# A change to a kernel

A Trainium2 kernel in Tile for eight cores. Each change is traced through the code before it is run; then its result is given, and at the end why.

## The inputs

From the reference program:

~~~python
kernel_name = 'mk_xattn_seq_d2_seqx_r4_41b850'
~~~

The reference program's inputs, by name, type and shape, before any split over the cores:

~~~text
x: bfloat16 [8, 512, 256]
ctx_1024: bfloat16 [8, 1024, 256]
L0_xattn_W_qkv: bfloat16 [768, 256]
L0_xattn_b_qkv: bfloat16 [768]
L0_xattn_W_o: bfloat16 [256, 256]
L0_xattn_b_o: bfloat16 [256]
L0_xattn_ln_gamma: bfloat16 [256]
L0_xattn_ln_beta: bfloat16 [256]
L1_xattn_Wq: bfloat16 [256, 256]
L1_xattn_bq: bfloat16 [256]
L1_xattn_Wk: bfloat16 [256, 256]
L1_xattn_bk: bfloat16 [256]
L1_xattn_Wv: bfloat16 [256, 256]
L1_xattn_bv: bfloat16 [256]
L1_xattn_Wo: bfloat16 [256, 256]
L1_xattn_bo: bfloat16 [256]
L1_xattn_ln_gamma: bfloat16 [256]
L1_xattn_ln_beta: bfloat16 [256]
~~~

## The kernel

This version passes the check below.

~~~python
import concourse.bass as bass
from concourse import mybir
BF = mybir.dt.bfloat16
F32 = mybir.dt.float32
I32 = mybir.dt.int32
ALU = mybir.AluOpType
ACTF = mybir.ActivationFunctionType
AX = mybir.AxisListType
ET = mybir.EngineType
ALL8 = ("core_a", "core_b", "hbm")
GROUPS = [list(range(8))]
TWO_ONES = 1.003662109375
def input_shard_spec():
    return {"x": (ALL8, None, None), "ctx_1024": (ALL8, None, None)}
def kernel(tc, ins, outs):
    from contextlib import ExitStack
    import struct
    nc = tc.nc
    P = 128
    NQT, NKT, QB = 4, 8, 256
    two_ones = struct.unpack("<f", struct.pack("<I", 0x3F803F80))[0]
    V, A, G, T, S = nc.vector, nc.scalar, nc.gpsimd, nc.tensor, nc.sync
    with ExitStack() as es:
        const = es.enter_context(tc.tile_pool(name="const", bufs=1))
        work = es.enter_context(tc.tile_pool(name="work", bufs=2))
        pp = es.enter_context(tc.tile_pool(name="pp", bufs=6))
        psS = es.enter_context(tc.tile_pool(name="psS", bufs=2, space=bass.MemoryType.PSUM))
        psM = es.enter_context(tc.tile_pool(name="psM", bufs=2, space=bass.MemoryType.PSUM))
        es.enter_context(tc.manual_schedule(engines={ET.PE, ET.Activation, ET.DVE, ET.SP}))
        ct = lambda shape, dt, name: const.tile(shape, dt, name=name)
        wt = lambda shape, dt, name: work.tile(shape, dt, name=name, tag=name)
        wqkv = [ct([P, 2, 256], BF, f"wqkv{i}") for i in range(3)]
        wsrc = ins["L0_xattn_W_qkv"][:, :].rearrange("(t p) c -> p t c", p=P)
        ctx = [ct([P, 4, 256], BF, f"ctx{i}") for i in range(2)]
        csrc = ins["ctx_1024"][0, :, :].rearrange("(p t) c -> p t c", p=P)
        xs = [ct([P, 2, 256], BF, f"xs{i}") for i in range(2)]
        xsrc = ins["x"][0, :, :].rearrange("(p t) c -> p t c", p=P)
        S.dma_start(out=ctx[0][:], in_=csrc[:, 0:4, :])
        A.dma_start(out=wqkv[1][:], in_=wsrc[:, 2:4, :])
        S.dma_start(out=xs[0][:], in_=xsrc[:, 0:2, :])
        A.dma_start(out=wqkv[0][:], in_=wsrc[:, 0:2, :])
        S.dma_start(out=ctx[1][:], in_=csrc[:, 4:8, :])
        A.dma_start(out=wqkv[2][:], in_=wsrc[:, 4:6, :])
        A.preload_act_table_set("natural_log_exp_and_others")
        ident = ct([P, P], BF, "ident")
        G.memset(ident[:], 1.0)
        G.affine_select(out=ident[:], in_=ident[:], compare_op=ALU.is_equal, fill=0.0, base=0,
                        pattern=[[-1, P]], channel_multiplier=1)
        u32 = lambda ap: ap.bitcast(F32)
        brow = ct([32, P], BF, "brow")
        G.memset(u32(brow[:]), 0.0)
        bqkv = ins["L0_xattn_b_qkv"]
        csplit = lambda ap: ap.rearrange("(c p) -> c p", p=P)
        def padded_bias(row, src):
            d = brow[row:row + 4, :]
            s = src.rearrange("(a j e d) -> a e j d", a=2, j=4, e=2)
            for a in range(2):
                for e in range(2):
                    r = row + 2 * a + e
                    G.dma_start(out=brow[r:r + 1, :].rearrange("o (j e d) -> o j e d", e=2, d=16)[:, :, e, :], in_=s[a:a + 1, e, :, :])
        padded_bias(0, bqkv[0:256])
        G.dma_start(out=brow[8:10, :], in_=csplit(bqkv[256:512]))
        wqT = [ct([P, 2, 2, 2, 4, 2, 16], BF, f"wqT{l}") for l in range(2)]
        G.memset(u32(wqT[0][:].rearrange("p c a e j f d -> p (c a e j f d)")), 0.0)
        vaug = [[ct([P, 16, 32], BF, f"vaug{l}_{k}") for k in range(NKT)] for l in range(2)]
        for k in range(NKT):
            G.memset(u32(vaug[0][k][:])[:, :, 8:16], two_ones)
        padded_bias(4, ins["L1_xattn_bq"][:])
        G.dma_start(out=brow[10:12, :], in_=csplit(ins["L1_xattn_bk"][:]))
        G.dma_start(out=brow[16:18, :], in_=csplit(ins["L1_xattn_ln_gamma"][:]))
        G.dma_start(out=brow[18:20, :], in_=csplit(ins["L1_xattn_ln_beta"][:]))
        G.dma_start(out=brow[20:22, :], in_=csplit(bqkv[512:768]))
        G.dma_start(out=brow[22:24, :], in_=csplit(ins["L1_xattn_bv"][:]))
        S.dma_start(out=xs[1][:], in_=xsrc[:, 2:4, :])
        wo = [ct([P, 2, 256], BF, f"wo{l}") for l in range(2)]
        S.dma_start(out=wo[0][:], in_=ins["L0_xattn_W_o"][:, :].rearrange("(t p) c -> p t c", p=P))
        w1 = {"Wo": wo[1]}
        for n in ("Wk", "Wv", "Wq"):
            w1[n] = ct([P, 2, 256], BF, "w1" + n)
        for n in ("Wk", "Wv", "Wq", "Wo"):
            S.dma_start(out=w1[n][:], in_=ins["L1_xattn_" + n][:, :].rearrange("(t p) c -> p t c", p=P))
        bc = {}
        for n, key in (("bo0", "L0_xattn_b_o"), ("g0", "L0_xattn_ln_gamma"), ("b0", "L0_xattn_ln_beta"), ("bo1", "L1_xattn_bo")):
            bc[n] = ct([P, 256], BF, "bc_" + n)
            S.dma_start(out=bc[n][:], in_=ins[key][:].partition_broadcast(P))
        ones = ct([P, P], F32, "ones")
        G.memset(ones[:], 1.0)
        G.memset(u32(wqT[1][:].rearrange("p c a e j f d -> p (c a e j f d)")), 0.0)
        wop = [ct([P, 2, 4, 4, 32], BF, f"wop{l}") for l in range(2)]
        for l in range(2):
            G.memset(u32(wop[l][:].rearrange("p o g j e -> p (o g j e)")), 0.0)
        for k in range(NKT):
            G.memset(u32(vaug[1][k][:])[:, :, 8:16], two_ones)
        biasT = ct([P, 32], F32, "biasT")
        def copy(out, in_, eng):
            A.copy(out, in_) if eng is A else eng.tensor_copy(out, in_)
        ctxT = [ct([P, 2, 512], BF, f"ctxT{i}") for i in range(2)]
        xT = [ct([P, 2, QB], BF, f"xT{i}") for i in range(2)]
        kT = [[ct([P, 1024], BF, f"kT{l}_{a}") for a in range(2)] for l in range(2)]
        qT = [[[ct([P, QB], BF, f"qT{l}_{b}_{g}") for g in range(4)] for b in range(2)] for l in range(2)]
        def mtile(n, dt):
            return psM.tile([P, n], dt, name="mt", tag="m")
        def stile(n, dt):
            return psS.tile([P, n], dt, name="st_", tag="s")
        def t_ctx(i, c, eng, alloc=mtile):
            ps = alloc(512, BF)
            for k in range(4):
                T.transpose(ps[:, k * P:(k + 1) * P], ctx[i][:, k, c * P:(c + 1) * P], ident[:])
            copy(ctxT[i][:, c, :], ps[:], eng)
        def t_x(i, eng, alloc=mtile):
            ps = alloc(512, BF)
            for c in range(2):
                for k in range(2):
                    T.transpose(ps[:, (2 * c + k) * P:(2 * c + k + 1) * P], xs[i][:, k, c * P:(c + 1) * P], ident[:])
            copy(xT[i][:].rearrange("p c q -> p (c q)"), ps[:], eng)
        def t_w(src, dst, eng, alloc=mtile):
            ps = alloc(512, BF)
            for c in range(2):
                for o in range(2):
                    T.transpose(ps[:, (2 * c + o) * P:(2 * c + o + 1) * P], src[:, o, c * P:(c + 1) * P], ident[:])
            copy(dst[:].rearrange("p c o -> p (c o)"), ps[:], eng)
        def t_wq(src, dst, engs, alloc=mtile):
            ps = alloc(512, BF)
            for c in range(2):
                for o in range(2):
                    T.transpose(ps[:, (2 * c + o) * P:(2 * c + o + 1) * P], src[:, o, c * P:(c + 1) * P], ident[:])
            v = ps[:].rearrange("p (n j e d) -> p n j e d", n=4, j=4, e=2)
            for e in range(2):
                d = dst[:].rearrange("p c a e j f d -> p (c a) e j f d")
                copy(d[:, :, e, :, e, :], v[:, :, :, e, :], engs[e])
        def evac(out, ps, scale, b, eng):
            if eng is A:
                A.activation(out, ps, ACTF.Identity, bias=b, scale=(1.0 if scale is None else scale))
            elif scale is None:
                V.tensor_scalar(out, ps, b, None, ALU.add)
            else:
                V.tensor_scalar(out, ps, scale, b, ALU.mult, ALU.add)
        def proj_k(l, a, h, w, scale, bcol, eng, alloc=mtile):
            ps = alloc(512, F32)
            for c in range(2):
                T.matmul(ps[:], w[:, c, a * P:(a + 1) * P], ctxT[h][:, c, :], start=(c == 0), stop=(c == 1))
            evac(kT[l][a][:, h * 512:(h + 1) * 512], ps[:], scale, biasT[:, bcol + a:bcol + a + 1], eng)
        def proj_q(l, b, g, srcT, scale, bcol, eng, alloc=mtile):
            ps = alloc(QB, F32)
            for c in range(2):
                T.matmul(ps[:], wqT[l][:, c, g // 2, g % 2].rearrange("p j f d -> p (j f d)"), srcT[:, c, :],
                         start=(c == 0), stop=(c == 1))
            evac(qT[l][b][g][:], ps[:], scale, biasT[:, bcol + g:bcol + g + 1], eng)
        def proj_v(l, kt, w, scale, eng, alloc=mtile):
            ps = alloc(256, F32)
            i = kt // 4
            for c in range(2):
                T.matmul(ps[:], ctxT[i][:, c, (kt % 4) * P:(kt % 4 + 1) * P], w[:, c, :], start=(c == 0), stop=(c == 1))
            o = vaug[l][kt][:, :, 0:16]
            v = ps[:].rearrange("p (h d) -> p h d", d=16)
            if scale is None:
                copy(o, v, eng)
            else:
                V.tensor_scalar(o, v, scale, None, ALU.mult)
        units = [(l, b, g, kp, j) for l in range(2) for b in range(2) for g in range(4) for kp in range(4) for j in range(4)]
        sizes = [3] * 84 + [2, 2]
        steps, p0 = [], 0
        for n in sizes:
            steps.append(list(range(p0, p0 + n)))
            p0 += n
        S_t, P_t, acc, onT = {}, {}, {}, {}
        where = {}
        def scores(s):
            st = psS.tile([P, 3, 2, QB], F32, name="st", tag="s")
            S_t[s] = st
            for kk in range(2):
                for i, u in enumerate(steps[s]):
                    l, b, g, kp, j = units[u]
                    kt = kp * 2 + kk
                    T.matmul(st[:, i, kk, :], kT[l][g // 2][32 * j:32 * j + 32, kt * P:(kt + 1) * P],
                             qT[l][b][g][32 * j:32 * j + 32, :], start=True, stop=True)
        def expo(s):
            n = len(steps[s])
            pt = pp.tile([P, 3, 2, QB], BF, name="pt", tag="pt")
            A.activation(pt[:, 0:n], S_t[s][:, 0:n], ACTF.Exp, scale=0.25)
            for i, u in enumerate(steps[s]):
                where[u] = (pt, i)
        def norm(l, b, g):
            a = acc[(l, b, g)]
            t1 = wt([P, QB // 32, 32], F32, "t1")
            V.transpose(t1[:].rearrange("p b e -> p (b e)"), a[:])
            rec = wt([P, QB // 32, 1], F32, "rec")
            V.reciprocal(rec[:], t1[:, :, 16:17])
            t2 = wt([P, QB // 32, 32], BF, "t2")
            V.tensor_tensor(t2[:], t1[:], rec[:].to_broadcast([P, QB // 32, 32]), ALU.mult)
            V.transpose(onT[(l, b)][:, g, :], t2[:].rearrange("p b e -> p (b e)"))
        def pv(us):
            fin = []
            for u in us:
                l, b, g, kp, j = units[u]
                if kp == 0 and j == 0:
                    if g == 0:
                        onT[(l, b)] = ct([P, 4, QB], BF, f"onT{l}_{b}")
                    acc[(l, b, g)] = mtile(QB, F32)
                if kp == 3 and j == 3:
                    fin.append((l, b, g))
            for kk in range(2):
                for u in us:
                    l, b, g, kp, j = units[u]
                    pt, i = where[u]
                    kt = kp * 2 + kk
                    h = (g // 2) * 8 + 2 * j + g % 2
                    T.matmul(acc[(l, b, g)][32 * j:32 * j + 32, :], vaug[l][kt][:, h, :], pt[:, i, kk, :],
                             start=(kt == 0), stop=(kt == NKT - 1))
            for f in fin:
                norm(*f)
        def out_proj(o, w, t):
            ps = mtile(256, F32)
            for g in range(4):
                T.matmul(ps[:], o[:, g, t * P:(t + 1) * P], w[:, g, :], start=(g == 0), stop=(g == 3))
            return ps
        woT = [ct([P, 4, 256], BF, f"woT{l}") for l in range(2)]
        woTp = [ct([P, 2, 256], BF, f"woTp{l}") for l in range(2)]
        bof = [ct([P, 256], F32, f"bof{l}") for l in range(2)]
        def wo_pad(l, src):
            for o in range(2):
                for a in range(2):
                    G.tensor_copy(wop[l][:, o, 2 * a:2 * a + 2, :, 0:16].rearrange("p e j d -> p j e d"),
                                  src[:, o, a * P:(a + 1) * P].rearrange("p (j e d) -> p j e d", e=2, d=16))
        def t_wo(l, gs, eng):
            ps = mtile(512, BF)
            for k, g in enumerate(gs):
                for o in range(2):
                    T.transpose(ps[:, (2 * k + o) * P:(2 * k + o + 1) * P], wop[l][:, o, g].rearrange("p j e -> p (j e)"), ident[:])
            copy(woT[l][:, gs[0]:gs[0] + 2, :].rearrange("p g o -> p (g o)"), ps[:], eng)
        bvl = [ct([P, 2, P], BF, f"bvl{l}") for l in range(2)]
        def bo_fold(l, scale, bcast):
            ps = mtile(256, F32)
            for c in range(2):
                V.tensor_copy(bvl[l][:, c, :], biasT[:, 20 + 2 * l + c:21 + 2 * l + c].to_broadcast([P, P]))
            for c in range(2):
                T.matmul(ps[:], bvl[l][:, c, :], woTp[l][:, c, :], start=(c == 0), stop=(c == 1))
            if scale is None:
                V.tensor_tensor(bof[l][:], ps[:], bcast[:], ALU.add)
            else:
                V.scalar_tensor_tensor(bof[l][:], ps[:], scale, bcast[:], ALU.mult, ALU.add)
        xb0 = [ct([P, 256], F32, f"xb0_{t}") for t in range(NQT)]
        xb1 = [ct([P, 256], F32, f"xb1_{t}") for t in range(NQT)]
        gam, tern = {}, {}
        def quant(n):
            part = ct([P, 1], F32, "part" + n)
            V.tensor_reduce(part[:], w1[n][:].rearrange("p t c -> p (t c)"), AX.X, ALU.add, apply_absolute_value=True)
            ps = mtile(1, F32)
            T.matmul(ps[:], ones[:], part[:], start=True, stop=True)
            gm = ct([P, 1], F32, "gam" + n)
            V.tensor_scalar(gm[:], ps[:], 1.0 / 65536, None, ALU.mult)
            thr = ct([P, 2], F32, "thr" + n)
            V.tensor_scalar(thr[:, 0:1], gm[:], 1e-5, 0.5, ALU.add, ALU.mult)
            V.tensor_scalar(thr[:, 1:2], gm[:], 1e-5, -0.5, ALU.add, ALU.mult)
            lt = wt([P, 2, 256], BF, "lt")
            V.tensor_scalar(lt[:], w1[n][:], thr[:, 1:2], None, ALU.is_lt)
            tr = ct([P, 2, 256], BF, "tern" + n)
            fl = lambda t: t[:].rearrange("p t c -> p (t c)")
            V.scalar_tensor_tensor(fl(tr), fl(w1[n]), thr[:, 0:1], fl(lt), ALU.is_gt, ALU.subtract)
            gam[n], tern[n] = gm, tr
        def rstd(var, name):
            v = wt([P, 2, 1], F32, name + "v")
            V.tensor_scalar(v[:], var, 1e-5, None, ALU.add)
            y = wt([P, 2, 1], F32, name + "y")
            V.tensor_scalar(y[:].bitcast(I32), v[:].bitcast(I32), -0.5, float(0x5F3759DF), ALU.mult, ALU.add)
            for _ in range(3):
                a = wt([P, 2, 1], F32, name + "a")
                V.tensor_tensor(a[:], y[:], y[:], ALU.mult)
                V.tensor_tensor(a[:], a[:], v[:], ALU.mult)
                V.tensor_scalar(a[:], a[:], -0.5, 1.5, ALU.mult, ALU.add)
                y2 = wt([P, 2, 1], F32, name + "z")
                V.tensor_tensor(y2[:], y[:], a[:], ALU.mult)
                y = y2
            return y
        mid = {}
        def mid0(b):
            o, mv, zs = onT[(0, b)], wt([P, 2, 2], F32, "mv"), []
            for tt in range(2):
                ps = out_proj(o, woT[0], tt)
                z = wt([P, 256], F32, f"z{tt}")
                V.tensor_tensor(z[:], ps[:], xb0[2 * b + tt][:], ALU.add)
                st = wt([P, 6], F32, "st6")
                V.bn_stats(st[:], z[:])
                V.bn_aggr(mv[:, tt, :], st[:])
                zs.append(z)
            r0 = rstd(mv[:, :, 1:2], "r0")
            mid[b] = (zs, mv, r0)
        def mid1(b):
            zs, mv, r0 = mid[b]
            mv1, x1s = wt([P, 2, 2], F32, "mv1"), []
            for tt in range(2):
                x1 = wt([P, 256], F32, f"x1{tt}")
                V.tensor_scalar(x1[:], zs[tt][:], mv[:, tt, 0:1], r0[:, tt, :], ALU.subtract, ALU.mult)
                V.tensor_tensor(x1[:], x1[:], bc["g0"][:], ALU.mult)
                V.tensor_tensor(x1[:], x1[:], bc["b0"][:], ALU.add)
                st = wt([P, 6], F32, "st7")
                V.bn_stats(st[:], x1[:])
                V.bn_aggr(mv1[:, tt, :], st[:])
                x1s.append(x1)
            r1 = rstd(mv1[:, :, 1:2], "r1")
            xns = []
            for tt in range(2):
                xn = wt([P, 256], BF, f"xn{tt}")
                V.tensor_scalar(xn[:], x1s[tt][:], mv1[:, tt, 0:1], r1[:, tt, :], ALU.subtract, ALU.mult)
                xns.append(xn)
                G.tensor_tensor(xb1[2 * b + tt][:], x1s[tt][:], bof[1][:], ALU.add)
            mid[b] = xns
        def mid2(b):
            xns = mid[b]
            xnT = wt([P, 2, QB], BF, "xnT")
            for c in range(2):
                ps = mtile(QB, BF)
                for tt in range(2):
                    T.transpose(ps[:, tt * P:(tt + 1) * P], xns[tt][:, c * P:(c + 1) * P], ident[:])
                V.tensor_scalar(xnT[:, c, :], ps[:], biasT[:, 16 + c:17 + c], biasT[:, 18 + c:19 + c], ALU.mult, ALU.add)
            mid[b] = xnT
        outv = outs[0][:, :, :].rearrange("r (p t) c -> p r t c", p=P)
        def finish(b):
            y = ct([P, 512], BF, f"y{b}")
            for tt in range(2):
                ps = out_proj(onT[(1, b)], woT[1], tt)
                V.scalar_tensor_tensor(y[:, tt * 256:(tt + 1) * 256], ps[:], gam["Wo"][:], xb1[2 * b + tt][:], ALU.mult, ALU.add)
            every = ct([P, 8, 512], BF, f"every{b}")
            with tc.collective(replica_groups=GROUPS, shared_outs=[every[:]], sems=1) as cc:
                (recv,) = cc.sems
                cc.remote_dma_broadcast_einops(every[:], y[:], remote_sem=recv, repeat="R p f -> S p R f")
                cc.wait_inc(recv, 16, acquire=[every[:]])
            for r0 in range(0, 8, 4):
                S.dma_start(out=outv[:, r0:r0 + 4, b * 2:b * 2 + 2, :],
                            in_=every[:, r0:r0 + 4, :].rearrange("p r (t c) -> p r t c", c=256))
        wkT = [ct([P, 2, 256], BF, f"wkT{l}") for l in range(2)]
        wvT = [ct([P, 2, 256], BF, f"wvT{l}") for l in range(2)]
        t_ctx(0, 0, V, stile)
        t_ctx(0, 1, A, stile)
        t_w(wqkv[1], wkT[0], V)
        t_x(0, A)
        bps = mtile(32, BF)
        T.transpose(bps[:], brow[:], ident[0:32, 0:32])
        V.tensor_copy(biasT[:], bps[:])
        t_wq(wqkv[0], wqT[0], [V, A])
        proj_k(0, 0, 0, wkT[0], None, 8, V, stile)
        proj_q(0, 0, 0, xT[0], None, 0, A, stile)
        scores(0)
        t_ctx(1, 0, V)
        t_ctx(1, 1, A)
        t_w(wqkv[2], wvT[0], V)
        scores(1)
        proj_k(0, 0, 1, wkT[0], None, 8, A)
        bg = {}
        def at(m, *fs):
            bg.setdefault(m, []).extend(fs)
        F = lambda f, *a: (lambda: f(*a))
        vf = lambda l, kt, w, sc: F(proj_v, l, kt, w, sc, V)
        at(0, *[vf(0, kt, wvT[0], None) for kt in range(4)], None)
        at(1, vf(0, 4, wvT[0], None), vf(0, 5, wvT[0], None), F(proj_q, 0, 0, 1, xT[0], None, 0, V), None)
        at(2, vf(0, 6, wvT[0], None), vf(0, 7, wvT[0], None), None, F(proj_q, 0, 0, 2, xT[0], None, 0, V), F(proj_k, 0, 1, 0, wkT[0], None, 8, V))
        at(3, F(proj_k, 0, 1, 1, wkT[0], None, 8, V), F(proj_q, 0, 0, 3, xT[0], None, 0, V))
        at(4, F(t_x, 1, V), F(t_w, wo[0], woTp[0], V))
        at(5, F(proj_q, 0, 1, 0, xT[1], None, 0, V), F(proj_q, 0, 1, 1, xT[1], None, 0, V), F(wo_pad, 0, wo[0]))
        at(6, F(proj_q, 0, 1, 2, xT[1], None, 0, V), F(proj_q, 0, 1, 3, xT[1], None, 0, V))
        at(7, F(t_wo, 0, [0, 1], V), F(t_wo, 0, [2, 3], V))
        def xb():
            bo_fold(0, None, bc["bo0"])
            for t in range(NQT):
                G.tensor_tensor(xb0[t][:], xs[t // 2][:, t % 2, :], bof[0][:], ALU.add)
        at(8, xb, F(quant, "Wk"))
        at(9, lambda: t_w(tern["Wk"], wkT[1], V), F(quant, "Wv"))
        at(10, lambda: t_w(tern["Wv"], wvT[1], V))
        at(11, F(quant, "Wq"))
        at(12, F(mid0, 0))
        at(13, lambda: t_wq(tern["Wq"], wqT[1], [V, V]), F(quant, "Wo"), lambda: wo_pad(1, tern["Wo"]))
        def bo1():
            t_w(tern["Wo"], woTp[1], V)
            bo_fold(1, gam["Wo"][:], bc["bo1"])
        k1 = lambda a, h: (lambda: proj_k(1, a, h, wkT[1], gam["Wk"][:], 10, V))
        v1 = lambda kt: (lambda: proj_v(1, kt, wvT[1], gam["Wv"][:], V))
        q1 = lambda b, g: (lambda: proj_q(1, b, g, mid[b], gam["Wq"][:], 4, V))
        at(14, bo1, F(mid1, 0))
        at(15, k1(0, 0), k1(0, 1))
        at(16, F(mid2, 0), v1(0))
        at(17, q1(0, 0), v1(1), v1(2))
        at(18, v1(3), v1(4), v1(5))
        at(19, v1(6), v1(7), q1(0, 1))
        at(20, k1(1, 0), k1(1, 1))
        at(21, q1(0, 2), q1(0, 3))
        at(23, F(mid0, 1))
        at(24, F(mid1, 1), F(t_wo, 1, [0, 1], V), F(t_wo, 1, [2, 3], V))
        at(26, F(mid2, 1))
        at(27, q1(1, 0), q1(1, 1))
        at(28, q1(1, 2), q1(1, 3))
        at(34, F(finish, 0))
        ns = len(steps)
        for m in range(0, ns // 2):
            expo(2 * m)
            if 2 * m + 2 < ns:
                scores(2 * m + 2)
            fs = bg.get(m, [])
            h = fs.index(None) if None in fs else (len(fs) + 1) // 2
            fs = [f for f in fs if f is not None]
            for f in fs[:h]:
                f()
            expo(2 * m + 1)
            if 2 * m + 3 < ns:
                scores(2 * m + 3)
            pv(steps[2 * m] + steps[2 * m + 1])
            for f in fs[h:]:
                f()
        finish(1)
~~~

## The check

Each version is built for the chip and then run in the instruction-level simulator with its race detector on. The run must end, and the outputs must be finite and agree with the reference within bounds. A version can fail by a data race, a semaphore race, a deadlock, NaN or inf, wrong values, a read of memory that it has not written, or a refusal by the build. The simulator fills memory that was never written with NaN and refuses most reads of bytes that still belong to an earlier tile. Tile gives a tile its slot at its first write; tiles of one tag take their slots in the order in which the code first writes them, while other ready work may be reordered; a deadlock over slots is found when the kernel is built.

## Change 1, to the kernel above

~~~diff
--- before.py
+++ after.py
@@ -9,7 +9,6 @@
 ET = mybir.EngineType
 ALL8 = ("core_a", "core_b", "hbm")
 GROUPS = [list(range(8))]
-TWO_ONES = 1.003662109375
 def input_shard_spec():
     return {"x": (ALL8, None, None), "ctx_1024": (ALL8, None, None)}
 def kernel(tc, ins, outs):
@@ -23,9 +22,10 @@
     with ExitStack() as es:
         const = es.enter_context(tc.tile_pool(name="const", bufs=1))
         work = es.enter_context(tc.tile_pool(name="work", bufs=2))
-        pp = es.enter_context(tc.tile_pool(name="pp", bufs=6))
+        pp = es.enter_context(tc.tile_pool(name="pp", bufs=12))
         psS = es.enter_context(tc.tile_pool(name="psS", bufs=2, space=bass.MemoryType.PSUM))
-        psM = es.enter_context(tc.tile_pool(name="psM", bufs=2, space=bass.MemoryType.PSUM))
+        psA = es.enter_context(tc.tile_pool(name="psA", bufs=1, space=bass.MemoryType.PSUM))
+        psM = es.enter_context(tc.tile_pool(name="psM", bufs=1, space=bass.MemoryType.PSUM))
         es.enter_context(tc.manual_schedule(engines={ET.PE, ET.Activation, ET.DVE, ET.SP}))
         ct = lambda shape, dt, name: const.tile(shape, dt, name=name)
         wt = lambda shape, dt, name: work.tile(shape, dt, name=name, tag=name)
@@ -35,43 +35,31 @@
         csrc = ins["ctx_1024"][0, :, :].rearrange("(p t) c -> p t c", p=P)
         xs = [ct([P, 2, 256], BF, f"xs{i}") for i in range(2)]
         xsrc = ins["x"][0, :, :].rearrange("(p t) c -> p t c", p=P)
+        bqkv = ins["L0_xattn_b_qkv"]
+        csplit = lambda ap: ap.rearrange("(c p) -> c p", p=P)
+        brow0 = ct([6, P], BF, "brow0")
         S.dma_start(out=ctx[0][:], in_=csrc[:, 0:4, :])
         A.dma_start(out=wqkv[1][:], in_=wsrc[:, 2:4, :])
         S.dma_start(out=xs[0][:], in_=xsrc[:, 0:2, :])
         A.dma_start(out=wqkv[0][:], in_=wsrc[:, 0:2, :])
-        S.dma_start(out=ctx[1][:], in_=csrc[:, 4:8, :])
-        A.dma_start(out=wqkv[2][:], in_=wsrc[:, 4:6, :])
+        S.dma_start(out=brow0[:], in_=csplit(bqkv[:]))
+        A.dma_start(out=ctx[1][:], in_=csrc[:, 4:8, :])
+        S.dma_start(out=wqkv[2][:], in_=wsrc[:, 4:6, :])
         A.preload_act_table_set("natural_log_exp_and_others")
+        S.dma_start(out=xs[1][:], in_=xsrc[:, 2:4, :])
+        u32 = lambda ap: ap.bitcast(F32)
         ident = ct([P, P], BF, "ident")
-        G.memset(ident[:], 1.0)
+        G.memset(u32(ident[:]), two_ones)
         G.affine_select(out=ident[:], in_=ident[:], compare_op=ALU.is_equal, fill=0.0, base=0,
                         pattern=[[-1, P]], channel_multiplier=1)
-        u32 = lambda ap: ap.bitcast(F32)
-        brow = ct([32, P], BF, "brow")
-        G.memset(u32(brow[:]), 0.0)
-        bqkv = ins["L0_xattn_b_qkv"]
-        csplit = lambda ap: ap.rearrange("(c p) -> c p", p=P)
-        def padded_bias(row, src):
-            d = brow[row:row + 4, :]
-            s = src.rearrange("(a j e d) -> a e j d", a=2, j=4, e=2)
-            for a in range(2):
-                for e in range(2):
-                    r = row + 2 * a + e
-                    G.dma_start(out=brow[r:r + 1, :].rearrange("o (j e d) -> o j e d", e=2, d=16)[:, :, e, :], in_=s[a:a + 1, e, :, :])
-        padded_bias(0, bqkv[0:256])
-        G.dma_start(out=brow[8:10, :], in_=csplit(bqkv[256:512]))
         wqT = [ct([P, 2, 2, 2, 4, 2, 16], BF, f"wqT{l}") for l in range(2)]
-        G.memset(u32(wqT[0][:].rearrange("p c a e j f d -> p (c a e j f d)")), 0.0)
+        V.memset(u32(wqT[0][:].rearrange("p c a e j f d -> p (c a e j f d)")), 0.0)
         vaug = [[ct([P, 16, 32], BF, f"vaug{l}_{k}") for k in range(NKT)] for l in range(2)]
         for k in range(NKT):
             G.memset(u32(vaug[0][k][:])[:, :, 8:16], two_ones)
-        padded_bias(4, ins["L1_xattn_bq"][:])
-        G.dma_start(out=brow[10:12, :], in_=csplit(ins["L1_xattn_bk"][:]))
-        G.dma_start(out=brow[16:18, :], in_=csplit(ins["L1_xattn_ln_gamma"][:]))
-        G.dma_start(out=brow[18:20, :], in_=csplit(ins["L1_xattn_ln_beta"][:]))
-        G.dma_start(out=brow[20:22, :], in_=csplit(bqkv[512:768]))
-        G.dma_start(out=brow[22:24, :], in_=csplit(ins["L1_xattn_bv"][:]))
-        S.dma_start(out=xs[1][:], in_=xsrc[:, 2:4, :])
+        brow1 = ct([10, P], BF, "brow1")
+        for k, n in enumerate(("bq", "bk", "ln_gamma", "ln_beta", "bv")):
+            G.dma_start(out=brow1[2 * k:2 * k + 2, :], in_=csplit(ins["L1_xattn_" + n][:]))
         wo = [ct([P, 2, 256], BF, f"wo{l}") for l in range(2)]
         S.dma_start(out=wo[0][:], in_=ins["L0_xattn_W_o"][:, :].rearrange("(t p) c -> p t c", p=P))
         w1 = {"Wo": wo[1]}
@@ -91,15 +79,33 @@
             G.memset(u32(wop[l][:].rearrange("p o g j e -> p (o g j e)")), 0.0)
         for k in range(NKT):
             G.memset(u32(vaug[1][k][:])[:, :, 8:16], two_ones)
-        biasT = ct([P, 32], F32, "biasT")
+        bT0 = ct([P, 6], F32, "bT0")
+        bT1 = ct([P, 10], F32, "bT1")
+        qb = [ct([P, 2, 2], F32, f"qb{l}") for l in range(2)]
+        emask = ct([P, 2], F32, "emask")
+        def bias_cols(l):
+            src, n, dst = ((brow0, 6, bT0), (brow1, 10, bT1))[l]
+            ps = mtile(n, BF)
+            T.transpose(ps[:], src[:], ident[0:n, 0:n])
+            V.tensor_copy(dst[:], ps[:])
+            V.tensor_tensor(qb[l][:], dst[:, 0:2].unsqueeze(2).to_broadcast([P, 2, 2]),
+                            emask[:].unsqueeze(1).to_broadcast([P, 2, 2]), ALU.mult)
         def copy(out, in_, eng):
             A.copy(out, in_) if eng is A else eng.tensor_copy(out, in_)
         ctxT = [ct([P, 2, 512], BF, f"ctxT{i}") for i in range(2)]
         xT = [ct([P, 2, QB], BF, f"xT{i}") for i in range(2)]
         kT = [[ct([P, 1024], BF, f"kT{l}_{a}") for a in range(2)] for l in range(2)]
         qT = [[[ct([P, QB], BF, f"qT{l}_{b}_{g}") for g in range(4)] for b in range(2)] for l in range(2)]
+        halves = {k: (pool.tile([P, 2, 256], F32, name="ps" + k), [0]) for k, pool in (("a", psA), ("m", psM))}
+        def half(k, n, dt):
+            t, turn = halves[k]
+            h = t[:, turn[0], :]
+            turn[0] ^= 1
+            return (h if dt == F32 else h.bitcast(dt))[:, 0:n]
         def mtile(n, dt):
-            return psM.tile([P, n], dt, name="mt", tag="m")
+            return half("m", n, dt)
+        def atile(n, dt):
+            return half("a", n, dt)
         def stile(n, dt):
             return psS.tile([P, n], dt, name="st_", tag="s")
         def t_ctx(i, c, eng, alloc=mtile):
@@ -119,15 +125,21 @@
                 for o in range(2):
                     T.transpose(ps[:, (2 * c + o) * P:(2 * c + o + 1) * P], src[:, o, c * P:(c + 1) * P], ident[:])
             copy(dst[:].rearrange("p c o -> p (c o)"), ps[:], eng)
-        def t_wq(src, dst, engs, alloc=mtile):
-            ps = alloc(512, BF)
-            for c in range(2):
-                for o in range(2):
-                    T.transpose(ps[:, (2 * c + o) * P:(2 * c + o + 1) * P], src[:, o, c * P:(c + 1) * P], ident[:])
-            v = ps[:].rearrange("p (n j e d) -> p n j e d", n=4, j=4, e=2)
+        def t_wq(src, dst, engs, halves=(0, 1), alloc=mtile):
+            n = len(halves)
+            ps = alloc(256 * n, BF)
+            for c in range(2):
+                for k, o in enumerate(halves):
+                    T.transpose(ps[:, (n * c + k) * P:(n * c + k + 1) * P], src[:, o, c * P:(c + 1) * P], ident[:])
+            v = ps[:].rearrange("p (c n j e d) -> p c n j e d", c=2, n=n, j=4, e=2)
             for e in range(2):
-                d = dst[:].rearrange("p c a e j f d -> p (c a) e j f d")
-                copy(d[:, :, e, :, e, :], v[:, :, :, e, :], engs[e])
+                for k, o in enumerate(halves):
+                    copy(dst[:, :, o, e, :, e, :], v[:, :, k, :, e, :], engs[e])
+        def t_wh(src, dst, o, eng, alloc=mtile):
+            ps = alloc(256, BF)
+            for c in range(2):
+                T.transpose(ps[:, c * P:(c + 1) * P], src[:, o, c * P:(c + 1) * P], ident[:])
+            copy(dst[:, :, o * P:(o + 1) * P], ps[:].rearrange("p (c o) -> p c o", c=2), eng)
         def evac(out, ps, scale, b, eng):
             if eng is A:
                 A.activation(out, ps, ACTF.Identity, bias=b, scale=(1.0 if scale is None else scale))
@@ -135,17 +147,18 @@
                 V.tensor_scalar(out, ps, b, None, ALU.add)
             else:
                 V.tensor_scalar(out, ps, scale, b, ALU.mult, ALU.add)
-        def proj_k(l, a, h, w, scale, bcol, eng, alloc=mtile):
-            ps = alloc(512, F32)
-            for c in range(2):
-                T.matmul(ps[:], w[:, c, a * P:(a + 1) * P], ctxT[h][:, c, :], start=(c == 0), stop=(c == 1))
-            evac(kT[l][a][:, h * 512:(h + 1) * 512], ps[:], scale, biasT[:, bcol + a:bcol + a + 1], eng)
-        def proj_q(l, b, g, srcT, scale, bcol, eng, alloc=mtile):
+        def proj_k(l, a, lo, n, w, scale, eng, alloc=mtile):
+            ps = alloc(n, F32)
+            h, r = lo // 512, lo % 512
+            for c in range(2):
+                T.matmul(ps[:], w[:, c, a * P:(a + 1) * P], ctxT[h][:, c, r:r + n], start=(c == 0), stop=(c == 1))
+            evac(kT[l][a][:, lo:lo + n], ps[:], scale, (bT0, bT1)[l][:, 2 + a:3 + a], eng)
+        def proj_q(l, b, g, srcT, scale, eng, alloc=mtile):
             ps = alloc(QB, F32)
             for c in range(2):
                 T.matmul(ps[:], wqT[l][:, c, g // 2, g % 2].rearrange("p j f d -> p (j f d)"), srcT[:, c, :],
                          start=(c == 0), stop=(c == 1))
-            evac(qT[l][b][g][:], ps[:], scale, biasT[:, bcol + g:bcol + g + 1], eng)
+            evac(qT[l][b][g][:], ps[:], scale, qb[l][:, g // 2, g % 2:g % 2 + 1], eng)
         def proj_v(l, kt, w, scale, eng, alloc=mtile):
             ps = alloc(256, F32)
             i = kt // 4
@@ -157,7 +170,11 @@
                 copy(o, v, eng)
             else:
                 V.tensor_scalar(o, v, scale, None, ALU.mult)
-        units = [(l, b, g, kp, j) for l in range(2) for b in range(2) for g in range(4) for kp in range(4) for j in range(4)]
+        plain = [(g, kp) for g in range(4) for kp in range(4)]
+        first = [(g, kp) for h in range(2) for g in range(2) for kp in (2 * h, 2 * h + 1)] + plain[8:]
+        units = [(l, b, g, kp, j) for l in range(2) for b in range(2) for g, kp in (plain if l or b else first) for j in range(4)]
+        pvord = list(range(0, 8)) + list(range(16, 24)) + list(range(8, 16)) + list(range(24, len(units)))
+        stepof = {}
         sizes = [3] * 84 + [2, 2]
         steps, p0 = [], 0
         for n in sizes:
@@ -194,13 +211,14 @@
             for u in us:
                 l, b, g, kp, j = units[u]
                 if kp == 0 and j == 0:
-                    if g == 0:
+                    if (l, b) not in onT:
                         onT[(l, b)] = ct([P, 4, QB], BF, f"onT{l}_{b}")
-                    acc[(l, b, g)] = mtile(QB, F32)
+                    acc[(l, b, g)] = atile(QB, F32)
                 if kp == 3 and j == 3:
                     fin.append((l, b, g))
-            for kk in range(2):
-                for u in us:
+            todo = [(gr, kk, u) for gr in sorted({units[u][:3] for u in us}) for kk in range(2) for u in us if units[u][:3] == gr]
+            if True:
+                for _, kk, u in todo:
                     l, b, g, kp, j = units[u]
                     pt, i = where[u]
                     kt = kp * 2 + kk
@@ -232,7 +250,7 @@
         def bo_fold(l, scale, bcast):
             ps = mtile(256, F32)
             for c in range(2):
-                V.tensor_copy(bvl[l][:, c, :], biasT[:, 20 + 2 * l + c:21 + 2 * l + c].to_broadcast([P, P]))
+                V.tensor_copy(bvl[l][:, c, :], (bT0[:, 4 + c:5 + c], bT1[:, 8 + c:9 + c])[l].to_broadcast([P, P]))
             for c in range(2):
                 T.matmul(ps[:], bvl[l][:, c, :], woTp[l][:, c, :], start=(c == 0), stop=(c == 1))
             if scale is None:
@@ -253,7 +271,7 @@
             V.tensor_scalar(thr[:, 0:1], gm[:], 1e-5, 0.5, ALU.add, ALU.mult)
             V.tensor_scalar(thr[:, 1:2], gm[:], 1e-5, -0.5, ALU.add, ALU.mult)
             lt = wt([P, 2, 256], BF, "lt")
-            V.tensor_scalar(lt[:], w1[n][:], thr[:, 1:2], None, ALU.is_lt)
+            G.tensor_scalar(lt[:], w1[n][:], thr[:, 1:2], None, ALU.is_lt)
             tr = ct([P, 2, 256], BF, "tern" + n)
             fl = lambda t: t[:].rearrange("p t c -> p (t c)")
             V.scalar_tensor_tensor(fl(tr), fl(w1[n]), thr[:, 0:1], fl(lt), ALU.is_gt, ALU.subtract)
@@ -273,18 +291,19 @@
                 y = y2
             return y
         mid = {}
-        def mid0(b):
-            o, mv, zs = onT[(0, b)], wt([P, 2, 2], F32, "mv"), []
-            for tt in range(2):
-                ps = out_proj(o, woT[0], tt)
-                z = wt([P, 256], F32, f"z{tt}")
-                V.tensor_tensor(z[:], ps[:], xb0[2 * b + tt][:], ALU.add)
-                st = wt([P, 6], F32, "st6")
-                V.bn_stats(st[:], z[:])
-                V.bn_aggr(mv[:, tt, :], st[:])
-                zs.append(z)
-            r0 = rstd(mv[:, :, 1:2], "r0")
-            mid[b] = (zs, mv, r0)
+        def mid0(b, tt):
+            if tt == 0:
+                mid[b] = ([], wt([P, 2, 2], F32, "mv"), None)
+            zs, mv, _ = mid[b]
+            ps = out_proj(onT[(0, b)], woT[0], tt)
+            z = wt([P, 256], F32, f"z{tt}")
+            V.tensor_tensor(z[:], ps[:], xb0[2 * b + tt][:], ALU.add)
+            st = wt([P, 6], F32, "st6")
+            V.bn_stats(st[:], z[:])
+            V.bn_aggr(mv[:, tt, :], st[:])
+            zs.append(z)
+            if tt == 1:
+                mid[b] = (zs, mv, rstd(mv[:, :, 1:2], "r0"))
         def mid1(b):
             zs, mv, r0 = mid[b]
             mv1, x1s = wt([P, 2, 2], F32, "mv1"), []
@@ -312,7 +331,7 @@
                 ps = mtile(QB, BF)
                 for tt in range(2):
                     T.transpose(ps[:, tt * P:(tt + 1) * P], xns[tt][:, c * P:(c + 1) * P], ident[:])
-                V.tensor_scalar(xnT[:, c, :], ps[:], biasT[:, 16 + c:17 + c], biasT[:, 18 + c:19 + c], ALU.mult, ALU.add)
+                V.tensor_scalar(xnT[:, c, :], ps[:], bT1[:, 4 + c:5 + c], bT1[:, 6 + c:7 + c], ALU.mult, ALU.add)
             mid[b] = xnT
         outv = outs[0][:, :, :].rearrange("r (p t) c -> p r t c", p=P)
         def finish(b):
@@ -330,79 +349,97 @@
                             in_=every[:, r0:r0 + 4, :].rearrange("p r (t c) -> p r t c", c=256))
         wkT = [ct([P, 2, 256], BF, f"wkT{l}") for l in range(2)]
         wvT = [ct([P, 2, 256], BF, f"wvT{l}") for l in range(2)]
+        V.tensor_reduce(emask[:], ident[:].rearrange("p (j e d) -> p e j d", j=4, e=2), AX.XY, ALU.add)
         t_ctx(0, 0, V, stile)
-        t_ctx(0, 1, A, stile)
-        t_w(wqkv[1], wkT[0], V)
-        t_x(0, A)
-        bps = mtile(32, BF)
-        T.transpose(bps[:], brow[:], ident[0:32, 0:32])
-        V.tensor_copy(biasT[:], bps[:])
-        t_wq(wqkv[0], wqT[0], [V, A])
-        proj_k(0, 0, 0, wkT[0], None, 8, V, stile)
-        proj_q(0, 0, 0, xT[0], None, 0, A, stile)
+        t_ctx(0, 1, A, mtile)
+        t_wh(wqkv[1], wkT[0], 0, V, mtile)
+        t_x(0, A, atile)
+        t_wq(wqkv[0], wqT[0], [V, A], (0,), atile)
+        bias_cols(0)
+        proj_k(0, 0, 0, 512, wkT[0], None, A, stile)
+        proj_q(0, 0, 0, xT[0], None, V, mtile)
         scores(0)
-        t_ctx(1, 0, V)
-        t_ctx(1, 1, A)
-        t_w(wqkv[2], wvT[0], V)
+        proj_q(0, 0, 1, xT[0], None, V, mtile)
         scores(1)
-        proj_k(0, 0, 1, wkT[0], None, 8, A)
-        bg = {}
-        def at(m, *fs):
-            bg.setdefault(m, []).extend(fs)
         F = lambda f, *a: (lambda: f(*a))
-        vf = lambda l, kt, w, sc: F(proj_v, l, kt, w, sc, V)
-        at(0, *[vf(0, kt, wvT[0], None) for kt in range(4)], None)
-        at(1, vf(0, 4, wvT[0], None), vf(0, 5, wvT[0], None), F(proj_q, 0, 0, 1, xT[0], None, 0, V), None)
-        at(2, vf(0, 6, wvT[0], None), vf(0, 7, wvT[0], None), None, F(proj_q, 0, 0, 2, xT[0], None, 0, V), F(proj_k, 0, 1, 0, wkT[0], None, 8, V))
-        at(3, F(proj_k, 0, 1, 1, wkT[0], None, 8, V), F(proj_q, 0, 0, 3, xT[0], None, 0, V))
-        at(4, F(t_x, 1, V), F(t_w, wo[0], woTp[0], V))
-        at(5, F(proj_q, 0, 1, 0, xT[1], None, 0, V), F(proj_q, 0, 1, 1, xT[1], None, 0, V), F(wo_pad, 0, wo[0]))
-        at(6, F(proj_q, 0, 1, 2, xT[1], None, 0, V), F(proj_q, 0, 1, 3, xT[1], None, 0, V))
-        at(7, F(t_wo, 0, [0, 1], V), F(t_wo, 0, [2, 3], V))
+        v0 = lambda kt: F(proj_v, 0, kt, wvT[0], None, V)
+        k0 = lambda a, lo: F(proj_k, 0, a, lo, 256, wkT[0], None, V)
+        q0 = lambda b, g: F(proj_q, 0, b, g, xT[b], None, V)
+        k1 = lambda a, lo: (lambda: proj_k(1, a, lo, 256, wkT[1], gam["Wk"][:], V))
+        v1 = lambda kt: (lambda: proj_v(1, kt, wvT[1], gam["Wv"][:], V))
+        q1 = lambda b, g: (lambda: proj_q(1, b, g, mid[b], gam["Wq"][:], V))
+        pvq = [pvord[i:i + 6] for i in range(0, len(pvord), 6)]
+        now = [0]
+        def pv_next():
+            if pvq and all(u in where for u in pvq[0]):
+                pv(pvq.pop(0))
         def xb():
             bo_fold(0, None, bc["bo0"])
             for t in range(NQT):
                 G.tensor_tensor(xb0[t][:], xs[t // 2][:, t % 2, :], bof[0][:], ALU.add)
-        at(8, xb, F(quant, "Wk"))
-        at(9, lambda: t_w(tern["Wk"], wkT[1], V), F(quant, "Wv"))
-        at(10, lambda: t_w(tern["Wv"], wvT[1], V))
-        at(11, F(quant, "Wq"))
-        at(12, F(mid0, 0))
-        at(13, lambda: t_wq(tern["Wq"], wqT[1], [V, V]), F(quant, "Wo"), lambda: wo_pad(1, tern["Wo"]))
+        bg = {
+            0: [F(t_ctx, 1, 0, V), F(t_ctx, 1, 1, V)],
+            1: [k0(0, 512), k0(0, 768)],
+            2: [F(t_w, wqkv[2], wvT[0], V), v0(0), v0(1)],
+            3: [v0(2), v0(3)],
+            4: [pv_next, v0(4)],
+            5: [v0(5), v0(6), v0(7)],
+            6: [F(t_wh, wqkv[1], wkT[0], 1, V), k0(1, 0)],
+            7: [F(t_wq, wqkv[0], wqT[0], [V, V], (1,)), k0(1, 256), q0(0, 2)],
+            8: [pv_next, q0(0, 3)],
+            9: [pv_next, k0(1, 512)],
+            10: [pv_next, k0(1, 768)],
+            11: [pv_next, F(t_x, 1, V)],
+            12: [pv_next],
+        }
+        late = [q0(1, 0), F(bias_cols, 1), q0(1, 1), F(t_w, wo[0], woTp[0], V), q0(1, 2), q0(1, 3), F(t_wo, 0, [0, 1], V), F(t_wo, 0, [2, 3], V), xb,
+                F(quant, "Wk"), F(quant, "Wv"), lambda: t_w(tern["Wk"], wkT[1], V), F(quant, "Wq"), lambda: t_w(tern["Wv"], wvT[1], V)]
+        s = 13
+        while late:
+            bg[s] = []
+            for _ in range(2 if s % 2 == 0 else 1):
+                if late:
+                    bg[s].append(late.pop(0))
+            s += 1
+        for s in range(13, 90, 2):
+            bg.setdefault(s, []).insert(0, pv_next)
+        def at(m, *fs):
+            bg.setdefault(m, []).extend(fs)
         def bo1():
             t_w(tern["Wo"], woTp[1], V)
             bo_fold(1, gam["Wo"][:], bc["bo1"])
-        k1 = lambda a, h: (lambda: proj_k(1, a, h, wkT[1], gam["Wk"][:], 10, V))
-        v1 = lambda kt: (lambda: proj_v(1, kt, wvT[1], gam["Wv"][:], V))
-        q1 = lambda b, g: (lambda: proj_q(1, b, g, mid[b], gam["Wq"][:], 4, V))
-        at(14, bo1, F(mid1, 0))
-        at(15, k1(0, 0), k1(0, 1))
-        at(16, F(mid2, 0), v1(0))
-        at(17, q1(0, 0), v1(1), v1(2))
-        at(18, v1(3), v1(4), v1(5))
-        at(19, v1(6), v1(7), q1(0, 1))
-        at(20, k1(1, 0), k1(1, 1))
-        at(21, q1(0, 2), q1(0, 3))
-        at(23, F(mid0, 1))
-        at(24, F(mid1, 1), F(t_wo, 1, [0, 1], V), F(t_wo, 1, [2, 3], V))
-        at(26, F(mid2, 1))
-        at(27, q1(1, 0), q1(1, 1))
-        at(28, q1(1, 2), q1(1, 3))
-        at(34, F(finish, 0))
+        at(24, F(mid0, 0, 0))
+        at(25, F(mid0, 0, 1))
+        at(27, k1(0, 0), lambda: t_wq(tern["Wq"], wqT[1], [V, V]))
+        at(28, F(mid1, 0), k1(0, 256))
+        at(29, F(quant, "Wo"), lambda: wo_pad(1, tern["Wo"]))
+        at(31, k1(0, 512), k1(0, 768))
+        at(33, bo1)
+        at(34, F(mid2, 0))
+        at(35, q1(0, 0), v1(0))
+        at(36, v1(1))
+        at(37, v1(2), v1(3))
+        at(38, q1(0, 1))
+        at(39, v1(4), v1(5))
+        at(40, v1(6))
+        at(41, v1(7))
+        at(42, k1(1, 0))
+        at(43, k1(1, 256), k1(1, 512))
+        at(44, k1(1, 768))
+        at(45, q1(0, 2), q1(0, 3))
+        at(47, F(mid0, 1, 0), F(mid0, 1, 1))
+        at(49, F(mid1, 1), F(t_wo, 1, [0, 1], V), F(t_wo, 1, [2, 3], V))
+        at(55, F(mid2, 1))
+        at(57, q1(1, 0), q1(1, 1))
+        at(59, q1(1, 2), q1(1, 3))
+        at(68, F(finish, 0))
         ns = len(steps)
-        for m in range(0, ns // 2):
-            expo(2 * m)
-            if 2 * m + 2 < ns:
-                scores(2 * m + 2)
-            fs = bg.get(m, [])
-            h = fs.index(None) if None in fs else (len(fs) + 1) // 2
-            fs = [f for f in fs if f is not None]
-            for f in fs[:h]:
+        for s in range(ns):
+            expo(s)
+            if s + 2 < ns:
+                scores(s + 2)
+            for f in bg.get(s, []):
                 f()
-            expo(2 * m + 1)
-            if 2 * m + 3 < ns:
-                scores(2 * m + 3)
-            pv(steps[2 * m] + steps[2 * m + 1])
-            for f in fs[h:]:
-                f()
+        while pvq:
+            pv_next()
         finish(1)
~~~

### Trace

1. Hunks in order.
- The unused constant `TWO_ONES` goes.
- `pp` grows from 6 to 12 buffers. `psM` drops to one buffer, and `psA` is new with one.
- `brow` becomes `brow0` [6,P] and `brow1` [10,P], and the loads move between queues. `ident` is filled through `u32`, and `wqT[0]` is zeroed by `V.memset`.
- `bT0`, `bT1`, `qb`, `emask` replace `biasT`. `half` hands out alternating 1 KiB halves of two bank-sized tiles.
- `t_wq` takes halves, `t_wh` is new, and `proj_k` takes `lo, n`.
- `units` is reordered, with `pvord`; `pv` sorts by group and uses `atile`.
- `quant` moves `lt` to G. `mid0` is split by `tt`.
- The prologue and whole background schedule are rewritten, keyed by step rather than by pair.

2. PSUM space. One `st` is 3*2*256*4 = 6144 bytes, so 3 banks, times 2 buffers = 6. `psA` and `psM` hold [P,2,256] F32 = 2 KiB each, one bank apiece. The total is 8 of 8, which fits.

3. Do two accumulations share the bank of `psA` while both are open? The Trainium skill (PSUM) states that a starting matmul clears the written bits of the whole bank in each quadrant it touches. `pvord` is 0..7, 16..23, 8..15, 24 and up. Under `first`, units 0..7 are g0 with kp 0,1; 8..15 are g1 with kp 0,1; 16..23 are g0 with kp 2,3. So g0 is consumed completely before g1.
- The batch that mixes g0 and g1 is `pvord[12:18]` = 20,21,22,23,8,9. `todo` walks `sorted` groups, so g0's last matmuls (kt=7) precede g1's kt=0.
- Inside a group, j selects a different quadrant, so four starts do not clear each other.
- Every `mtile` accumulation is issued start to stop inside one function on PE, which is manually ordered.
The accumulations survive.

4. Can DVE read one half while PE writes the other? `norm` transposes `a` from one half of `psA` while the next group starts in the other. Both are views of one tile, and same-bank accesses by two engines within a tensor are serialized. No collision follows.

5. Score row tiles: `st[:, i, kk, :]` gives each i its own bank, and both kk writes there use the same j. Within one step's `st`, different row tiles therefore hit different banks.

6. Slots of `pt`. `pv_next` fires at 4, 8, 9, 10, 11, 12, 13, 15, and so on.
- Batch 0 at step 4 frees pts 0 and 1. Batch 1 at step 8 needs units 6,7,16..19 (steps 2,5,6), all exponentiated.
- Batch 2 at 9 frees 2, 6, 7; batch 3 at 10 frees 3, 4, 5; batches 4 and 5 follow at 11 and 12.
- At most eight are live at step 9, below 12.
- Middle: batch 6 (units 36..41) runs at 13, after `expo(13)`. Last: batch 42 (units 252..255) runs at 85.
No cycle over slots.

7. Bias columns. `brow0` rows are q 0-1, k 2-3, v 4-5; `brow1` rows are bq, bk, gamma, beta, bv. The readers use 2+a, 4+c and 6+c, with 8+c for bv, which match. `emask[p,e]` sums an identity row over the columns of block e, so it is 1 exactly where partition p lies in block e. `qb[:, g//2, g%2]` then equals the old padded bias.

8. Layer 0 order.
- `scores(5)`, issued at step 3, needs g0 kp2 columns 512..767: `k0(0, 512)` ran at 1, after `t_ctx(1, ...)` at 0.
- `scores(10)`, issued at 8, needs `k0(1, 0)` at 6 and `q0(0, 2)` at 7.
- `scores(13)`, issued at 11, needs `k0(1, 512)` at 9.
- `scores(21)`, issued at 19, needs `q0(1, 0)` at 13, after `t_x` at 11.
- Batch 0 needs `v0(0)`..`v0(3)`, done by step 3; batch 1 needs `v0(4)`..`v0(7)`, done at step 5.
These hold.

9. Removed calls. The old schedule held `F(wo_pad, 0, wo[0])` at pair 5. In the new `bg`, `late` and `at` lists the only such call is `wo_pad(1, tern["Wo"])` at 29. Who then fills `wop[0]` before `t_wo(0, [0, 1], V)` at 17? Only its zeroing memset does. `woT[0]` becomes all zeros, and `mid0` gets a zero projection, losing layer 0's attention apart from the folded bias. The bytes are written, so this is a wrong-value fault, its size dependent on weight scales that are not printed.

10. Does each moved background function still follow its producers? `late` runs 13..22: `bias_cols(1)` at 14, `xb` at 18, `quant("Wk")` at 19, `quant("Wv")` and `t_w(tern["Wk"])` at 20, `quant("Wq")` at 21, and `t_w(tern["Wv"])` at 22. Those producers precede their readers.
- `mid0(0, 0)` at 24 needs `onT[(0,0)]`, whose last batch, 10 (units 60..65), ran at 21. That holds.
- `mid1(0)` is placed at 28. Its unchanged last lines include `G.tensor_tensor(xb1[2 * b + tt][:], x1s[tt][:], bof[1][:], ALU.add)`. The only writer of `bof[1]` is `bo_fold(1, ...)`, called from `bo1`. The new list has `at(33, bo1)`, and `quant("Wo")`, which feeds it, is at 29. The old schedule had `at(14, bo1, F(mid1, 0))`, with the writer ahead.

11. Can reordering rescue that read? Dependencies are recorded in trace order, so a read traced at step 28 and a write traced at step 33 give a write-after-read edge. The write is kept after the read. `bof[1]` is a fresh `const` tile with no earlier write or memset, and it has no slot until its first write. The read of all 256 columns meets memory that no instruction has written, on every schedule and for both `tt`.

12. Remaining places, briefly.
- Layer 1: `scores(42)` at step 40 needs `k1(0, *)` by 31 and `q1(0, 0)` at 35; batch 21 at 43 needs `v1` values finished at 41. `finish(0)` at 68 follows batch 31 at 63.
- `lt` on G reads SBUF tiles only, so GpSimd's lack of PSUM access is not met.
- `pp` adds 6*3072 bytes = 18 KiB; the const tiles come to roughly 115 KiB, so the total is well below the limit.

13. Weighing. Two faults stand: the missing `wo_pad(0, ...)`, which gives finite but wrong layer 0 results, and the read of `bof[1]` five steps before its writer. The second is certain and is caught at the read itself, before any output comparison; if the read were let through, NaN would spread through `xb1`. The forecast is a failure by reading never-written memory.

Verdict before the run: it reads memory that it has not written, or goes out of bounds (chance of passing: 2 in 100).

### Result

The version read memory that it had not written, or went out of bounds.

~~~text
concourse.bass_interp.WorkerFailure: Worker process crashed during simulation: 1 (exit code 1), 2 (exit code 1), 3 (exit code 1), 4 (exit code 1), 5 (exit code 1), 6 (exit code 1), 7 (exit code 1), 8 (exit code 1)
Worker 1 raised RuntimeError: Attempt to read data for sbuf tensor bof1_236 (id: 80) accessed memory that's uninitialized
(The other workers' errors are in this exception's `raised`, and on stderr.)
~~~

## Trying a fix

Steps 10 and 11 found this fault: `bof1_236` is `bof[1]`, an SBUF tensor, and the read is `mid1(0)`'s. The patch runs `mid1(0)` after `bo1` at 33, ahead of `mid2(0)`. Step 9's missing `wo_pad(0, wo[0])` is restored at 12.

~~~diff
--- before.py
+++ after.py
@@ -391,5 +391,5 @@
             10: [pv_next, k0(1, 768)],
             11: [pv_next, F(t_x, 1, V)],
-            12: [pv_next],
+            12: [pv_next, F(wo_pad, 0, wo[0])],
         }
         late = [q0(1, 0), F(bias_cols, 1), q0(1, 1), F(t_w, wo[0], woTp[0], V), q0(1, 2), q0(1, 3), F(t_wo, 0, [0, 1], V), F(t_wo, 0, [2, 3], V), xb,
@@ -412,8 +412,8 @@
         at(25, F(mid0, 0, 1))
         at(27, k1(0, 0), lambda: t_wq(tern["Wq"], wqT[1], [V, V]))
-        at(28, F(mid1, 0), k1(0, 256))
+        at(28, k1(0, 256))
         at(29, F(quant, "Wo"), lambda: wo_pad(1, tern["Wo"]))
         at(31, k1(0, 512), k1(0, 768))
-        at(33, bo1)
+        at(33, bo1, F(mid1, 0))
         at(34, F(mid2, 0))
         at(35, q1(0, 0), v1(0))
~~~

`quant("Wo")` at 29 feeds `bo1` at 33, so `bof[1]` is written before both reads. `mid2(0)` at 34 and `q1(0, 0)` at 35 still follow, and `scores(42)` comes at 40. `wop[0]` is filled before `t_wo` at 17. No tile or PSUM space is added, and the `z`, `mv` and `r0` tiles are next allocated at 47. The remaining risk is a fault that the crash hid in layer 1 or in the halves of the shared PSUM banks. Chance of passing: 87 in 100.

The patched version passed the check.

The run confirms that writing `bof[1]` ahead of `mid1(0)` removes the refused read and that no further fault stops the check; it was not run on a chip. The patch cures the fault. It gives up the early place of `mid1(0)`, 33 instead of 28. Calling `quant("Wo")` and `bo1` earlier would be another place to mend. The restored `wo_pad(0, wo[0])` was never run alone, so its need rests on the code.

## Why change 1 failed

A tile's write has to be traced before its read: the dependency follows the order of the code, so a write issued later can only be held behind that read. The rule comes from the code's order and the message. In the passing kernel `at(14, bo1, F(mid1, 0))` protected these lines, the writer listed first.

The second fault has its own rule: a buffer that a memset has zeroed reads as written, so a lost fill shows only in the values. Before the change `F(wo_pad, 0, wo[0])` at pair 5 stood ahead of `t_wo` at pair 7.

The refusal is the simulator's; without it, whatever bytes the tile held would enter `xb1[0]` and `xb1[1]` and then the output through `finish(0)` (not run).

The trace in hindsight. Steps 10 and 11 decided it.

Two statements are false. Step 8: "batch 1 needs `v0(4)`..`v0(7)`". Batch 1 holds units 6, 7 and 16 to 19, so kp 1 and 2, which needs `v0(2)` to `v0(5)`; `v0(6)` and `v0(7)` are first needed by batch 2. Its conclusion stands. Step 12: "`scores(42)` at step 40 needs `k1(0, *)` by 31". `scores(42)` holds units 126 to 128, and only unit 128 is of layer 1, with g0 and kp 0, so of layer 1's keys it needs only `k1(0, 0)`, run at 27. In the same line, batch 21 needs only `v1(0)` and `v1(1)`, run at 35 and 36, and not the values finished at 41. The conclusions there stand as well.

Step 9's second fault is real in the code: `wop[0]` stays zero. No run shows it, because the crash came first and the patched version mends both faults at once. The const total in step 12 was only estimated. The build found no deadlock over slots, as step 6 says. The patched version keeps the bank layout of steps 2 to 5 and passed the whole check with it.

To carry over. When a background schedule is rewritten by step number, list for each scheduled function every tile it reads and check that the call that writes it still exists and sits at an earlier place, including reads in lines the diff leaves unchanged.
